# A change to a kernel

A Trainium2 kernel in raw Bass. Each change is traced through the code before it is run; then its result is given, and at the end why.

## The inputs

The reference program's inputs, by name, type and shape:

~~~text
x: float32 [2048, 256]
adj: int32 [2048, 2048]
L0_gnn_W: float32 [256, 256]
L1_gnn_W_nb: float32 [256, 256]
L1_gnn_b_nb: float32 [256]
L1_gnn_W_line: float32 [256, 256]
L1_gnn_b_line: float32 [256]
L2_gnn_W: float32 [256, 256]
L2_gnn_attn: float32 [512, 1]
L3_gnn_WQ: float32 [256, 256]
L3_gnn_WK: float32 [256, 256]
L3_gnn_WV: float32 [256, 256]
L3_gnn_we: float32 [1, 32]
L3_gnn_be: float32 [1]
~~~

## The kernel

This version passes the check below. Parts that the changes do not touch are left out, as marked.

~~~python
from contextlib import ExitStack
import numpy as np
import concourse.bass as bass
from concourse import mybir
ALU = mybir.AluOpType
ACT = mybir.ActivationFunctionType
F32 = mybir.dt.float32
F16 = mybir.dt.float16
BF16 = mybir.dt.bfloat16
F8 = mybir.dt.float8e4
U8 = mybir.dt.uint8
U16 = mybir.dt.uint16
# ... lines 13 to 16 left out
P = 128
N, D, H = 2048, 256, 8
DH = D // H
T = N // P
K = D // P
CH = 512
C = N // CH
TC = CH // P
# ... lines 25 to 27 left out
NEG = -(2.0 ** 120)
# ... lines 29 to 32 left out
UNIT_UP = 2.0 ** 13
E_UP = 2.0 ** 14
UNIT_DOWN = 0.5 / UNIT_UP ** 2
# ... lines 36 to 38 left out
W0, WNB, WLINE, W2, WQ, WK, WV, WS, WE = range(9)
# ... lines 40 to 45 left out
A_XB = A_UB + 4 * N
A_F = A_XB + 4 * N
A_X = A_F + 24576
# ... lines 49 to 51 left out
def adjacency_net(nc, x, adj, weights, attn, b_nb, b_line, we, be, out, stop):
    with ExitStack() as ctx:
        def sb(name, shape, dt):
            return ctx.enter_context(nc.sbuf_tensor(name, shape, dt))
        def sem(name):
            return ctx.enter_context(nc.semaphore(name))
        arena = sb("arena", [P, A_END], U8)
        SIZE = {F32: 4, F16: 2, BF16: 2, F8: 1, U8: 1, U16: 2, I32: 4, U32: 4}
        def at(offset, shape, dt):
            n = SIZE[dt]
            for s in shape:
                n *= s
            a = arena[:, offset:offset + n]
            if dt is not U8:
                a = a.bitcast(dt)
            if len(shape) == 2:
                a = a.rearrange("p (a b) -> p a b", a=shape[0])
            if len(shape) == 3:
                a = a.rearrange("p (a b c) -> p a b c", a=shape[0], b=shape[1])
            if len(shape) == 4:
                a = a.rearrange("p (a b c d) -> p a b c d", a=shape[0], b=shape[1], c=shape[2])
            return a
# ... lines 74 to 77 left out
        xs = at(A_X, [T, D], F32)
# ... lines 79 to 101 left out
        cols = sb("cols", [P, 8, T], F32)
        s12 = sb("s12", [P, T, 2], F32)
        tiny = sb("tiny", [P, 16], F32)
        wmax, wpow, wup, kG, kL, kI = (wsc[:, i, :] for i in range(6))
        veps, std, r2, nbias, nsq, ucol, acol, bcol = (cols[:, i, :] for i in range(8))
        psum = ctx.enter_context(nc.psum_tensor("psum", [P, 8, CH], F32))
# ... lines 108 to 113 left out
        def stage_end(eng, k):
            eng.drain().then_inc(barrier_sem, 1)
            eng.wait_ge(barrier_sem, 5 * k)
# ... lines 117 to 129 left out
        def load_sync(sp):
            with sp.Fori(0, T // 4) as i:
                for b in range(4):
                    sp.wait_ge(bb_ok, i * 4 + b + 1)
                    sp.dma_start(adjb[b], adj_t[:, bass.ds(i * 4 + b, 1), :]).then_inc(adj_ld[b], 16)
            sp.dma_start(xs, x_t).then_inc(x_ld, 16)
        def load_weights(eng):
            for i, w in enumerate(weights):
                eng.dma_start(wraw[:, i], w.rearrange("(k p) o -> p k o", p=P)).then_inc(w_ld, 16)
            a = attn.rearrange("(a d) o -> (o a) d", a=2)
            for i in range(2):
                eng.dma_start(ab[:, i], a[i].partition_broadcast(P)).then_inc(w_ld, 16)
            for i in range(4):
                eng.dma_start(wec[DH * i:DH * i + DH, :], we.rearrange("o d -> d o")).then_inc(w_ld, 16)
            eng.dma_start(bec[:], be.partition_broadcast(P)).then_inc(w_ld, 16)
        def keep_tile(eng, copy, i, b):
            n = i * 4 + b
            eng.wait_ge(bb_ok, n + 5)
            eng.sem_inc(gate if b % 2 == 0 else gate_pool, 1)
            copy(no_edge[:, bass.ds(n, 1), :].rearrange("p a j -> p (a j)"), bb[b % 2]).then_inc(m_ok[b % 2], 1)
        def load_pool(pool):
# ... lines 151 to 158 left out
            nc.gpsimd.tensor_scalar(off_diag[:], ident32[:], -1.0, 1.0, ALU.mult, ALU.add).then_inc(consts_ok, 1)
# ... lines 160 to 164 left out
            pool.sem_inc(m_ok[1], 1)
# ... lines 166 to 168 left out
        def load_tensor(pe):
            pe.wait_ge(consts_ok, 3)
            pe.sem_inc(tp_ok, 2)
# ... lines 172 to 178 left out
        def load_scalar(act):
            load_weights(act)
            act.sem_inc(mt_ok, 2)
            act.sem_inc(m_ok[0], 1)
            def copy(dst, src):
                return act.activation(dst, src, ACT.Copy)
            with act.Fori(0, T // 4) as i:
                for b in range(4):
# ... lines 187 to 189 left out
                    act.sem_inc(gate, 1)
# ... lines 191 to 193 left out
        def load_vector(dve):
# ... lines 195 to 210 left out
            dve.sem_inc(bb_ok, 4)
# ... lines 212 to 245 left out
            dve.wait_ge(consts_ok, 6 + H)
# ... lines 247 to 251 left out
        class Front:
            def __init__(self, name):
# ... lines 254 to 259 left out
                self.post_a = sem(name + "_post_act")
                self.post_v = sem(name + "_post_dve")
                self.a0, self.std_ok = sem(name + "_a"), sem(name + "_std")
            def vector(self, dve):
                dve.wait_ge(x_ld, 16)
                for t in range(T):
                    dve.bn_stats(st6[:, t], xs[:, t]).then_inc(self.stats, 1)
# ... lines 267 to 270 left out
                dve.tensor_scalar(veps, mv[:, :, 1], EPS, None, ALU.add).then_inc(self.stats, 1)
                dve.wait_ge(self.std_ok, 1)
                dve.reciprocal(nsq, std).then_inc(self.stats, 1)
# ... lines 274 to 292 left out
            def scalar(self, act):
# ... lines 294 to 296 left out
                def relu(g):
                    if g >= 2:
                        act.wait_ge(self.split_ok, 2 * (g - 1))
                    for t in range(TC):
                        i = TC * g + t
                        act.activation(h32[g % 2][:, t], xs[:, i], ACT.Relu, scale=r2[:, i:i + 1],
                                       bias=nbias[:, i:i + 1]).then_inc(self.h_ok, 1)
                def turn(g):
# ... lines 305 to 307 left out
                    act.activation(hT[g % 2].rearrange("p a b c -> p (a b c)"), tp(g % 2), ACT.Copy
# ... lines 309 to 321 left out
            def tensor(self, pe):
                def turn(g):
# ... lines 324 to 326 left out
                    for hl in range(2):
                        for k in range(K):
                            for t in range(TC):
                                c = ((hl * K + k) * TC + t) * P
                                last = pe.transpose(tp(g % 2)[:, c:c + P], hn[g % 2][:, hl, t, P * k:P * k + P],
# ... lines 332 to 345 left out
        def product(pe, dst, lhs, rhs):
            n = 0
            for a, b in TERMS:
                for k in range(K):
                    last = pe.matmul(dst, lhs(a, k), rhs(b, k), start=(n == 0), stop=(n == len(TERMS) * K - 1))
                    n += 1
            return last
        def lin_bank(t):
            return psum[:, 4 + t, :]
        def linear_rows(w, n, front):
            def linear(pe, g):
# ... lines 357 to 363 stand in the diff
                return last
            return linear
        gf = at(A_UB, [T, D], F32)
        WhnT = at(A_R3, [2, K, N], F16)
        u_b = at(A_UB, [N], F32)
        whn32 = [at(A_F + 4096 * b, [TC, D], F32) for b in range(2)]
        whn = [at(A_F + 8192 + 4096 * b, [2, TC, D], F16) for b in range(2)]
        junk = at(A_F + 18432, [D], F32)
        l0b_v, l0b_a, l0b_t = sem("l0_unit_rows"), sem("l0_unit_kept"), sem("l0_unit_turned")
        l0n, l0n_a, l0u = sem("l0_norms"), sem("l0_sqrt"), sem("l0_u")
        l0u_a = sem("l0_u_kept")
        def l0_post_act(act, g):
            f = fronts[0]
            act.wait_ge(f.lin_ok, g + 1)
            act.activation(gf[:, TC * g:TC * g + TC], psum[:, 4:8, 0:D], ACT.Copy, scale=G_DOWN).then_inc(f.post_a, 1)
        def l0_post_dve(dve, g):
            f = fronts[0]
            dve.wait_ge(f.post_a, g + 1)
            i = TC * g
            dve.tensor_copy(G[:, i:i + TC, 0, 0:D], gf[:, i:i + TC]).then_inc(f.post_v, 1)
            dve.wait_ge(f.post_v, 2 * g + 1)
            dve.tensor_tensor(G[:, i:i + TC, 1, 0:D], gf[:, i:i + TC], G[:, i:i + TC, 0, 0:D], ALU.subtract
                              ).then_inc(f.post_v, 1)
        def l0_unit_vector(dve):
            for t in range(T):
                dve.wait_ge(l0n, t) if t else None
                dve.tensor_tensor_reduce(junk, gf[:, t], gf[:, t], 1.0, 0.0, ALU.mult, ALU.add, nsq[:, t:t + 1]
# ... lines 391 to 393 left out
            dve.tensor_scalar(tiny[:, 2:3], kG[:, W0:W0 + 1].bitcast(I32), 2.0 ** -23, -127.0, ALU.mult, ALU.add
                              ).then_inc(l0n, 1)
            dve.wait_ge(l0n_a, 2)
            dve.reciprocal(ucol, std).then_inc(l0n, 1)
            dve.wait_ge(l0n, T + 3)
            dve.tensor_scalar(tiny[:, 3:4], tiny[:, 2:3], LN2 / 2, None, ALU.mult).then_inc(l0n, 1)
            dve.wait_ge(l0n, T + 4)
            dve.tensor_scalar(acol, bcol, 0.25, tiny[:, 3:4], ALU.mult, ALU.add).then_inc(l0n, 1)
            dve.wait_ge(l0n, T + 5)
            dve.tensor_scalar(bcol, acol, -0.5 * float(np.log(L0_EPS)), None, ALU.add).then_inc(l0n, 1)
            for g in range(C):
# ... lines 405 to 414 left out
                dve.tensor_tensor(whn[b][:, 1], whn32[b], whn[b][:, 0], ALU.subtract).then_inc(l0b_v, 1)
                dve.wait_ge(l0b_v, 6 * g + 6)
        def l0_unit_tensor(pe):
            for g in range(C):
# ... lines 419 to 421 left out
                for hl in range(2):
                    for k in range(K):
                        for t in range(TC):
                            c = ((hl * K + k) * TC + t) * P
                            last = pe.transpose(tp(g % 2)[:, c:c + P], whn[g % 2][:, hl, t, P * k:P * k + P],
                                                ident16[:])
                last.then_inc(l0b_t, 1)
            for g in range(C):
                if g == 0:
                    pe.wait_ge(fronts[0].post_a, C)
                for t in range(TC):
                    i = TC * g + t
                    last = pe.matmul(psum[:, 4 + g, P * t:P * t + P], acol[:, i:i + 1].to_broadcast([P, P]), ident32[:],
                                     start=True, stop=True)
                last.then_inc(l0u, 1)
        def l0_unit_scalar(act):
            act.wait_ge(l0n, T + 1)
            act.activation(std, veps, ACT.Sqrt).then_inc(l0n_a, 1)
            act.activation(bcol, veps, ACT.Ln).then_inc(l0n_a, 1)
            for g in range(C):
                act.wait_ge(l0b_t, g + 1)
                act.activation(WhnT[:, :, :, CH * g:CH * g + CH], tp(g % 2).rearrange("p (a b c) -> p a b c", a=2, b=K),
                               ACT.Copy).then_inc(l0b_a, 1)
            for g in range(C):
                act.wait_ge(l0u, g + 1)
                act.wait_ge(l0b_v, 6 * C)
                act.activation(u_b[:, CH * g:CH * g + CH], psum[:, 4 + g, :], ACT.Copy).then_inc(l0u_a, 1)
        den = [at(A_F + 2048 * b, [CH], F32) for b in range(2)]
        sim = [at(A_F + 4096 + 2048 * b, [CH], F32) for b in range(2)]
        num = [at(A_F + 8192 + 2048 * b, [CH], F32) for b in range(2)]
        num_hl = [at(A_F + 12288 + 2048 * b, [2, CH], F16) for b in range(3)]
        el_tmp = at(A_F + 18432, [D + 2], F32)
        el_tmp2 = at(A_F + 18432 + 1040, [D], F32)
        el_tmp3 = at(A_F + 18432 + 2064, [D], F32)
        class Attention:
            def __init__(self, name):
                self.scores = sem(name + "_scores")
                self.den = sem(name + "_den")
                self.rec = sem(name + "_rec")
                self.sim = sem(name + "_sim")
                self.num = sem(name + "_num")
                self.hi = sem(name + "_hi")
                self.lo = sem(name + "_lo")
                self.summed = sem(name + "_summed")
                self.taken = sem(name + "_taken")
                self.ep = sem(name + "_epilogue")
# ... lines 468 to 481 stand in the diff
            last.then_inc(A.summed, 1)
        def l0_tensor(pe):
            A = A0
            pe.sem_inc(A.scores, 3)
            pe.sem_inc(A.summed, 3)
            with pe.Fori(0, C) as c:
                def scores(j):
                    pe.wait_ge(A.sim, c * T + j + 1)
                    dst = psum[:, S_BANK[j % 3], :]
                    pe.matmul(dst, ident[:], no_edge_T[:, j, bass.ds(c * CH, CH)], start=True, stop=False)
                    m = 0
                    for a, b in TERMS:
                        for k in range(K):
                            m += 1
                            last = pe.matmul(dst, WhnT[:, a, k, P * j:P * j + P], WhnT[:, b, k, bass.ds(c * CH, CH)],
                                             start=False, stop=(m == 3 * K))
# ... lines 498 to 500 left out
                for j in range(T):
                    if j + 2 < T:
                        scores(j + 2)
                    av_step(pe, A, c, j)
        def l0_scalar(act):
            A = A0
            act.sem_inc(A.den, 3)
            act.sem_inc(A.num, 3)
            act.sem_inc(A.hi, 3)
            with act.Fori(0, C) as c:
                def den_(j):
                    act.wait_ge(A.sim, c * T + j + 2)
                    act.sem_inc(gate, 1)
                    act.activation(den[j % 2], u_b[:, bass.ds(c * CH, CH)], ACT.Tanh, bias=bcol[:, j:j + 1]
                                   ).then_inc(A.den, 1)
                den_(0)
                den_(1)
                for j in range(T):
                    n = c * T + j
                    act.wait_ge(A.sim, n + 4)
                    act.wait_ge(A.lo, n + 2)
                    act.activation(num[j % 2], sim[j % 2], ACT.Exp, scale=UNIT_DOWN).then_inc(A.num, 1)
                    act.wait_ge(A.summed, n + 1)
                    act.activation(num_hl[j % 3][:, 0], sim[j % 2], ACT.Exp, scale=UNIT_DOWN).then_inc(A.hi, 1)
                    if j + 2 < T:
                        den_(j + 2)
        def l0_vector(dve):
            A = A0
            dve.sem_inc(A.sim, 3)
            dve.sem_inc(A.lo, 3)
            dve.sem_inc(A.taken, 1)
            dve.sem_inc(A.ep, 1)
            with dve.Fori(0, C) as c:
                def lo_(j):
                    n = c * T + j
                    dve.wait_ge(A.hi, n + 4)
                    dve.tensor_tensor(num_hl[j % 3][:, 1], num[j % 2], num_hl[j % 3][:, 0], ALU.subtract
                                      ).then_inc(A.lo, 1)
                for j in range(T):
                    n = c * T + j
                    dve.wait_ge(A.den, n + 4)
                    dve.wait_ge(A.scores, n + 4)
                    dve.wait_ge(A.hi, n + 2)
                    dve.scalar_tensor_tensor(sim[j % 2], den[j % 2], ABOVE_ONE, psum[:, S_BANK[j % 3], :],
                                             ALU.add, ALU.mult).then_inc(A.sim, 1)
                    if j >= 1:
                        lo_(j - 1)
                lo_(T - 1)
                dve.wait_ge(A.summed, c * T + T + 3)
                for t in range(TC):
                    o = psum[:, t, :]
                    k0 = 3 * t
                    dve.wait_ge(A.ep, c * 12 + k0 + 1)
                    dve.reciprocal(tiny[:, 0:1], o[:, D:D + 1]).then_inc(A.ep, 1)
                    dve.wait_ge(A.ep, c * 12 + k0 + 2)
                    dve.tensor_scalar(tiny[:, 1:2], tiny[:, 0:1], kG[:, W0:W0 + 1], None, ALU.mult).then_inc(A.ep, 1)
                    dve.wait_ge(A.ep, c * 12 + k0 + 3)
                    x_i = xs[:, bass.ds(c * TC + t, 1), :].rearrange("p a d -> p (a d)")
                    last = dve.scalar_tensor_tensor(x_i, o[:, 0:D], tiny[:, 1:2], x_i, ALU.mult, ALU.add
                                                    ).then_inc(A.ep, 1)
                dve.wait_ge(A.ep, c * 12 + 13)
                dve.sem_inc(A.taken, 1)
        class Spread:
            def __init__(self, name, bank):
                self.bank, self.out, self.kept = bank, sem(name + "_out"), sem(name + "_kept")
            def tensor(self, pe, col):
                for g in range(C):
                    for t in range(TC):
                        last = pe.matmul(psum[:, self.bank + g, P * t:P * t + P],
                                         col(TC * g + t).to_broadcast([P, P]), ident32[:], start=True, stop=True)
                    last.then_inc(self.out, 1)
            def scalar(self, act, dst):
                for g in range(C):
                    act.wait_ge(self.out, g + 1)
                    act.activation(dst[:, CH * g:CH * g + CH], psum[:, self.bank + g, :], ACT.Copy
                                   ).then_inc(self.kept, 1)
        gfb = [at(A_UB + 4096 * b, [TC, D], F32) for b in range(2)]
        zline = at(A_XB, [TC, D], F32)
        b_rows = at(A_XB + 4096, [2, D], F32)
        z_t = at(A_XB + 6144, [D], F32)
        b_ld = sem("bias_loaded")
        def l1_load(sp):
            sp.dma_start(b_rows[:, 0], b_nb.partition_broadcast(P)).then_inc(b_ld, 16)
            sp.dma_start(b_rows[:, 1], b_line.partition_broadcast(P)).then_inc(b_ld, 16)
        def split_post_act(i):
            def post(act, g):
                f = fronts[i]
                act.wait_ge(f.lin_ok, g + 1)
                if g >= 2:
                    act.wait_ge(f.post_v, f.per_v * (g - 1))
                act.activation(gfb[g % 2], psum[:, 4:8, 0:D], ACT.Copy, scale=G_DOWN).then_inc(f.post_a, 1)
                if i == 2:
                    act.activation(s12[:, TC * g:TC * g + TC, :], psum[:, 4:8, D:D + 2], ACT.Identity,
                                   scale=kL[:, WS:WS + 1]).then_inc(f.post_a, 1)
            return post
        def split_post_dve(i):
# ... lines 597 to 618 stand in the diff
        keep = [at(A_R3 + 4096 * b, [N], BF16) for b in range(2)]
        keepT = [at(A_R3 + 8192 + 4096 * b, [T, P], BF16) for b in range(2)]
        cap = at(A_UB, [N], BF16)
        e_ok, run_ok, keep_ok = sem("l1_edges"), sem("l1_count"), sem("l1_keep")
        kt_ok, ktc_ok, agg_ok = sem("l1_keep_turned"), sem("l1_keepT"), sem("l1_summed")
        l1_c, l1_share, l1_out = sem("l1_consts"), sem("l1_share"), sem("l1_out")
        rate, some = ucol, std
        def need(eng, s, v):
            if not isinstance(v, int) or v > 0:
                eng.wait_ge(s, v)
        def has(n, delay):
            return not isinstance(n, int) or 0 <= n - delay < T
        def l1_steps(eng, step):
            for n in range(4):
                step(n, n % 2)
            with eng.Fori(2, T // 2) as i:
# ... lines 635 to 638 left out
        def l1_scalar(act):
            def step(n, b):
                if has(n, 0):
                    need(act, run_ok, n - 1)
                    act.sem_inc(gate, 1)
                    act.activation(edge[b], no_edge[:, bass.ds(n, 1), :].rearrange("p a j -> p (a j)"), ACT.Copy,
                                   scale=-1.0, bias=1.0).then_inc(e_ok, 1)
                if has(n, 1):
                    need(act, kt_ok, n)
                    need(act, agg_ok, n - 2)
                    act.activation(keepT[1 - b].rearrange("p j i -> p (j i)"), tp(1 - b, BF16), ACT.Copy
                                   ).then_inc(ktc_ok, 1)
            l1_steps(act, step)
        def l1_vector(dve):
            def step(n, b):
                total = run[b][:, N:N + 1]
                if has(n, 0):
# ... lines 656 to 658 left out
                    dve.tensor_tensor_scan(run[b][:, 1:N + 1], edge[b], cap, 0.0, ALU.add, ALU.min
                                           ).then_inc(run_ok, 1)
                if has(n, 3):
# ... lines 662 to 664 left out
                    dve.scalar_tensor_tensor(z_t, psum[:, 5 - b, 0:D], rate[:, bass.ds(n - 3, 1)], b_rows[:, 0],
                                             ALU.mult, ALU.add).then_inc(l1_out, 1)
                if has(n, 0):
                    need(dve, run_ok, n + 1)
                    dve.tensor_scalar(tiny[:, 0:1], total, 1.0, None, ALU.max).then_inc(l1_share, 1)
# ... lines 670 to 672 left out
                if has(n, 0):
                    need(dve, l1_share, n * 4 + 1)
                    dve.reciprocal(tiny[:, 1:2], tiny[:, 0:1]).then_inc(l1_share, 1)
                if has(n, 3):
                    x_i = xs[:, bass.ds(n - 3, 1), :].rearrange("p a d -> p (a d)")
# ... lines 678 to 680 left out
                if has(n, 0):
# ... lines 682 to 684 left out
                    dve.tensor_scalar(some[:, bass.ds(n, 1)], total, 1.0, None, ALU.min).then_inc(l1_share, 1)
# ... lines 686 to 698 left out
        def l1_tensor(pe):
            def step(n, b):
# ... lines 701 to 707 left out
                if has(n, 2):
                    need(pe, ktc_ok, n - 1)
                    need(pe, l1_out, n * 3 - 11)
                    for j in range(T):
                        for hl in range(2):
                            last = pe.matmul(psum[:, 4 + b, 0:D], keepT[b][:, j], G[:, j, hl, 0:D],
                                             start=(j == 0 and hl == 0), stop=(j == T - 1 and hl == 1))
                    last.then_inc(agg_ok, 1)
            l1_steps(pe, step)
        s2_b = at(A_UB, [N], F32)
        a_b = at(A_R3, [N], F32)
        b_b = at(A_R3 + 8192, [N], F32)
        colsum = at(A_XB, [D + 2], F32)
        mneg = [at(A_F + 4096 * b, [N], BF16) for b in range(2)]
        mjunk = [at(A_F + 8192 * (b + 1), [N], F32) for b in range(2)]
        mxcol, s2fifth, empty = nsq, r2, nbias
# ... lines 724 to 726 left out
        def l2_pre_vector(dve):
            dve.wait_ge(spread_s2.kept, C)
            for t in range(T):
# ... lines 730 to 732 left out
                dve.tensor_tensor_reduce(mjunk[t % 2], mneg[t % 2], s2_b, 1.0, 2 * NEG, ALU.add, ALU.max,
# ... lines 734 to 741 left out
            step(dve.tensor_tensor(acol, s1, mxcol, ALU.add))
            step(dve.scalar_tensor_tensor(bcol, acol, 0.2, acol, ALU.mult, ALU.max))
            step(dve.tensor_tensor(acol, s1, bcol, ALU.subtract))
            step(dve.scalar_tensor_tensor(bcol, s1, 0.2, bcol, ALU.mult, ALU.subtract))
            step(dve.tensor_scalar(empty, mxcol, 0.5 * NEG, None, ALU.is_lt))
            step(dve.tensor_scalar(s2fifth, s12[:, :, 1], 0.2, None, ALU.mult))
        def l2_pre_tensor(pe):
            spread_s2.tensor(pe, lambda i: s12[:, i, 1:2])
            for j in range(T):
                for hl in range(2):
                    last = pe.matmul(psum[:, 0, 0:D + 1], ones16[:], G[:, j, hl, 0:D + 1],
                                     start=(j == 0 and hl == 0), stop=(j == T - 1 and hl == 1))
            last.then_inc(cs_ok, 1)
            pe.wait_ge(spread_s2.kept, C)
# ... lines 756 to 759 left out
        def l2_pre_scalar(act):
            spread_s2.scalar(act, s2_b)
            for t in range(T):
                if t >= 2:
                    act.wait_ge(mx_ok, t - 1)
                act.activation(mneg[t % 2], no_edge[:, t], ACT.Copy, scale=NEG).then_inc(mneg_ok, 1)
            act.wait_ge(cs_ok, 1)
            act.activation(colsum[:, 0:D + 1], psum[:, 0, 0:D + 1], ACT.Copy).then_inc(csk_ok, 1)
            spread_a.scalar(act, a_b)
            spread_b.scalar(act, b_b)
# ... lines 770 to 783 stand in the diff
                    act.activation(den[j % 2], b_b[:, bass.ds(c * CH, CH)], ACT.Identity, bias=s2fifth[:, j:j + 1]
                                   ).then_inc(A.den, 1)
                fifth(0)
                fifth(1)
                for j in range(T):
                    n = c * T + j
                    act.wait_ge(A.sim, n + 4)
                    act.wait_ge(A.lo, n + 2)
                    act.activation(num[j % 2], sim[j % 2], ACT.Exp).then_inc(A.num, 1)
                    act.wait_ge(A.num, n + 4)
                    act.wait_ge(A.summed, n + 1)
# ... lines 795 to 810 stand in the diff
                    dve.scalar_tensor_tensor(num_hl[j % 3][:, 1], num[j % 2], E_UP, num_hl[j % 3][:, 0], ALU.mult,
                                             ALU.subtract).then_inc(A.lo, 1)
                for j in range(T):
                    n = c * T + j
                    dve.wait_ge(A.den, n + 4)
                    dve.wait_ge(A.num, n + 2)
                    dve.scalar_tensor_tensor(sim[j % 2], a_b[:, bass.ds(c * CH, CH)], s12[:, j, 1:2], den[j % 2],
                                             ALU.add, ALU.max).then_inc(A.rec, 1)
                    dve.wait_ge(A.rec, n + 4)
                    dve.tensor_tensor(sim[j % 2], sim[j % 2],
                                      no_edge_T[:, j, bass.ds(c * CH, CH)], ALU.add
# ... lines 822 to 854 stand in the diff
        k4 = at(A_K4, [H, N], F16)
        q_lin = sem("f3_qk_linear")
        vf = zline
        def l3_linear(pe, g):
            f = fronts[3]
            if g >= 1:
                pe.wait_ge(f.post_a, 3 * g)
            for w, bank in ((wsq, 4), (wsk, 6)):
                for d in range(K):
                    last = product(pe, psum[:, bank + d, :], lambda hl, k: w[:, hl, k, P * d:P * d + P],
                                   lambda hl, k: hT[g % 2][:, hl, k])
            last.then_inc(q_lin, 1)
            pe.wait_ge(f.post_a, 3 * g + 1)
            for t in range(TC):
                last = product(pe, psum[:, 4 + t // 2, D * (t % 2):D * (t % 2) + D],
                               lambda hl, k: hT[g % 2][:, hl, k, P * t:P * t + P], lambda hl, k: wsv[:, hl, k])
            return last
        def l3_post_act(act, g):
            f = fronts[3]
            act.wait_ge(q_lin, g + 1)
            if g >= 1:
                act.wait_ge(f.post_v, 6 * g)
            act.activation(gfb[0].rearrange("p t d -> p (t d)"), psum[:, 4:6, :].rearrange("p a b -> p (a b)"),
                           ACT.Copy, scale=-G_DOWN).then_inc(f.post_a, 1)
            act.activation(gfb[1].rearrange("p t d -> p (t d)"), psum[:, 6:8, :].rearrange("p a b -> p (a b)"),
                           ACT.Identity, scale=sc[:, 5:6], bias=wec[:, 0:1]).then_inc(f.post_a, 1)
            act.wait_ge(f.lin_ok, g + 1)
            act.activation(vf.rearrange("p t d -> p (t d)"), psum[:, 4:6, :].rearrange("p a b -> p (a b)"),
                           ACT.Copy, scale=G_DOWN).then_inc(f.post_a, 1)
        def l3_post_dve(dve, g):
            f = fronts[3]
            r = TC * g
            for i, (src, dst) in enumerate((
                    (gfb[0].rearrange("p t d -> p (t d)").rearrange("p (a b) -> p a b", a=K),
                     lambda hl: q_c[:, :, hl, CH * g:CH * g + CH]),
                    (gfb[1].rearrange("p t d -> p (t d)").rearrange("p (a b) -> p a b", a=K),
                     lambda hl: k_c[:, :, hl, CH * g:CH * g + CH]),
                    (vf, lambda hl: G[:, r:r + TC, hl, 0:D]))):
                dve.wait_ge(f.post_a, 3 * g + i + 1)
                dve.tensor_copy(dst(0), src).then_inc(f.post_v, 1)
                dve.wait_ge(f.post_v, 6 * g + 2 * i + 1)
# ... lines 896 to 919 stand in the diff
        HB = 2 * CH
        SLOTS = [(0, 0)] + [s for h in range(1, H) for s in ((h, 0), (h - 1, 1))] + [(H - 1, 1)]
        FIRST, SECOND = ({h: SLOTS.index((h, q)) for h in range(H)} for q in range(2))
        m3 = [at(A_F + 8192 * b, [N], F32) for b in range(2)]
        hb = [at(A_F + 16384 + 4096 * b, [T, P], U16) for b in range(2)]
        bits = at(A_W, [N], U16)
        x_in = [at(A_W + 4096 + 1024 * b, [D], F32) for b in range(2)]
        res = [at(A_W + 6144 + 1024 * b, [D], F32) for b in range(2)]
        o_hi = at(A_W + 8192, [D], F32)
        ms = [at(o, [N], F32) for o in (A_X, A_X + 8192, A_W + 9216)]
        picks = [at(A_SG + 16384 * b, [H, N], F8) for b in range(2)]
# ... lines 931 to 936 left out
        row_min = sb("row_min", [P, 2, H], F32)
# ... lines 938 to 940 left out
        def steps(eng, step):
            step(0, 0, 0)
            step(1, 0, 1)
            with eng.Fori(1, T // 2 - 1) as i:
# ... lines 945 to 950 left out
        def l3_tensor(pe):
            def step(n, k, par):
                def scores(s):
                    h, q = SLOTS[s]
                    buf = (s + PS_OFF[par]) % 3
                    if isinstance(n, int) and n == 0 and q == 0 and h == H // 2:
                        pe.wait_ge(lay_late, 16 * 4)
# ... lines 958 to 962 left out
                    for c in range(2):
                        last = pe.matmul(psum[:, 2 * buf + c, :], q4[:, h, bass.ds(n * P, P)],
                                         k4[:, h, HB * q + CH * c:HB * q + CH * c + CH], start=True, stop=True)
                    last.then_inc(sc_ok, 1)
                def pack(g):
                    need(pe, sg_ok, n * 8)
                    need(pe, pe_ok, n * 4 - 4 + g)
                    pe.sem_inc(gate_t, 1)
                    for kb in range(TC):
                        for h in range(H):
                            j = TC * g + kb
                            c = P * kb
                            last = pe.matmul(psum[:, 6, c:c + P], picks[1 - par][:, h, P * j:P * j + P],
                                             head_bit[:, h], start=(h == 0), stop=(h == H - 1))
                    last.then_inc(pk_ok, 1)
                def values(d, h):
# ... lines 979 to 981 left out
                    for j in range(T):
                        last = pe.matmul(psum[:, 7, 64 * h:64 * h + 64], hb[h % 2][:, j].bitcast(F16),
                                         G[:, j, :, DH * h:DH * h + DH], start=(j == 0), stop=(j == T - 1))
                    last.then_inc(av_ok, 1)
                for s in range(16):
                    if has(n, 0):
                        scores(s)
                    for h in range(H):
                        if PE_VALUES[h] == 16 + s and has(n, 2):
                            values(2, h)
                    for g in range(C):
                        if PE_PACK[g] == s and has(n, 1):
                            pack(g)
# ... lines 995 to 1001 stand in the diff
        def l3_vector(dve):
            def step(n, k, par):
                def scan(s):
                    h, q = SLOTS[s]
                    buf = (s + PS_OFF[par]) % 3
                    need(dve, sc_ok, n * 16 + s + 1)
                    if q == 0:
                        if h >= 3:
# ... lines 1010 to 1017 left out
                    dve.sem_inc(gate_v, 1)
                    part = slice(HB * q, HB * q + HB)
                    dve.tensor_tensor_reduce(ms[ms_of(par, h)][:, part],
                                             psum[:, 2 * buf:2 * buf + 2, :].rearrange("p a b -> p (a b)"),
                                             m3[par][:, part], 1.0, -0.5 * NEG if q == 0 else row_min[:, 0, h:h + 1],
                                             ALU.add, ALU.min, row_min[:, q, h:h + 1]).then_inc(tt_ok, 1)
# ... lines 1024 to 1028 left out
                def take():
                    need(dve, oa_ok, n - 1)
                    lo = psum[:, 7, :].rearrange("p (h a d) -> p h a d", h=H, a=2)[:, :, 1, :]
                    dve.scalar_tensor_tensor(o_hi.rearrange("p (h d) -> p h d", h=H), lo, sc[:, 6:7],
                                             o_hi.rearrange("p (h d) -> p h d", h=H), ALU.mult, ALU.add
                                             ).then_inc(od_ok, 1)
                def add_x():
# ... lines 1036 to 1038 left out
                    dve.tensor_tensor(res[par], o_hi, x_in[par], ALU.add).then_inc(od_ok, 1)
                for s in range(16):
# ... lines 1041 to 1046 left out
                    for h in range(H):
# ... lines 1048 to 1051 left out
            dve.tensor_scalar(sc[:, 6:7], kG[:, WV:WV + 1], 1.0 / 16, None, ALU.mult).then_inc(l3c, 1)
            dve.tensor_scalar(sc[:, 7:8], bec[:], -1.0, None, ALU.mult).then_inc(l3c, 1)
            dve.wait_ge(l3c, 2)
            dve.sem_inc(od_ok, 4)
            steps(dve, step)
        l3c = sem("l3_const")
        def l3_scalar(act):
            def step(n, k, par):
                def sign(h):
# ... lines 1061 to 1063 left out
                    act.sem_inc(gate, 1)
                    act.activation(picks[par][:, h], ms[ms_of(par, h)], ACT.Sign, bias=row_min[:, 1, h:h + 1],
                                   scale=-1.0, saturate=False).then_inc(sg_ok, 1)
                def to_bits(g):
                    need(act, pk_ok, n * 4 - 4 + g + 1)
                    need(act, up_ok, n * 8 - 8)
                    act.activation(bits[:, CH * g:CH * g + CH], psum[:, 6, :], ACT.Copy, bias=float(2 ** H - 1)
                                   ).then_inc(pe_ok, 1)
                def mask(m):
                    if m > 1 or not isinstance(m, int):
                        act.wait_ge(tt_ok, m * 16 - 16)
                    act.sem_inc(gate, 1)
                    act.activation(m3[m % 2 if isinstance(m, int) else 1 - par],
                                   no_edge[:, bass.ds(m, 1), :].rearrange("p a j -> p (a j)"), ACT.Identity,
                                   scale=-NEG, bias=sc[:, 7:8]).then_inc(m3_ok, 1)
                if isinstance(n, int) and n == 0:
                    mask(0)
                for h in range(H):
# ... lines 1082 to 1085 left out
                    if h == 1 and has(n, 2):
                        need(act, av_ok, n * 8 - 8)
                        need(act, od_ok, n * 2 - 4 + 4)
                        hi = psum[:, 7, :].rearrange("p (h a d) -> p h a d", h=H, a=2)[:, :, 0, :]
                        act.activation(o_hi.rearrange("p (h d) -> p h d", h=H), hi, ACT.Identity, scale=sc[:, 6:7]
                                       ).then_inc(oa_ok, 1)
                    if h < 4 and has(n, 1):
                        to_bits(h)
            act.wait_ge(l3c, 2)
# ... lines 1095 to 1101 stand in the diff
            with sp.Fori(0, T // 2) as i:
                for par in range(2):
                    n = i * 2 + par
                    sp.wait_ge(od_ok, n * 2 + 2)
                    sp.dma_start(x_in[par], x_save[:, bass.ds(n, 1), :]).then_inc(xt_ld[par], 16)
                    sp.wait_ge(od_ok, n * 2 + 6)
                    sp.dma_start(out_t[:, bass.ds(n, 1), :], res[par]).then_inc(st_ok[par], 16)
            for s in st_ok:
                sp.wait_ge(s, 16 + 16 * (T // 2))
        fronts = {}
        def new_front(i, name, copies, adds_to_x, w, n, pa, pv, linear=None):
            f = Front(name)
            f.copies, f.adds_to_x = copies, adds_to_x
# ... lines 1115 to 1123 left out
        def finish_sync(sp):
            sp.dma_start(out_t, xs).then_inc(x_ld, 16)
            sp.wait_ge(x_ld, 32)
# ... lines 1127 to 1147 left out
        def run_stages(eng, name):
            for k, s in enumerate(stages):
                if name in s:
                    s[name](eng)
                stage_end(eng, k + 1)
        @block.sync
        def _(sp):
            run_stages(sp, "sync")
# ... lines 1156 to 1169 left out
def kernel(**inputs):
# ... lines 1171 to 1175 left out
    def given(name, array):
        arrays[name] = np.ascontiguousarray(array)
        return nc.dram_tensor(name, array.shape, mybir.dt.from_np(array.dtype), kind="ExternalInput").ap()
# ... lines 1179 to 1189 left out
~~~

## The check

Each version is built for the chip and then run in the instruction-level simulator with its race detector on. The run must end, and the outputs must be finite and agree with the reference within bounds. A version can fail by a data race, a semaphore race, a deadlock, NaN or inf, wrong values, a read of memory that it has not written, or a refusal by the build. The simulator fills memory that was never written with NaN and refuses most reads of bytes that still belong to an earlier tile. The race detector takes semaphore waits and drains, with what follows from them, as order. Queue order serves between TensorE's matmuls and transposes, except in the row-tile case below; on another engine it does not order a compute instruction's write after an earlier compute instruction's read, whatever the distance. It also counts as data races, when nothing orders them, two engines on one PSUM bank and 32-partition quadrant, reads included; two matmuls from different row tiles of one tiling mode into one bank and quadrant; and two Pool instructions in which different Q7 cores both read or both write the same 16 partitions, the cores being counted from each operand's start partition. A wait on an engine's compute instruction covers its earlier compute instructions. Most reads of SBUF or PSUM bytes last written under another tensor's name are refused, padding included.

## Change 1, to the kernel above

~~~diff
--- before.py
+++ after.py
@@ -357,7 +357,7 @@
                 if g >= 1:
                     pe.wait_ge(front().post_a, front().copies * g)
                     if front().adds_to_x:
-                        pe.wait_ge(front().post_v, front().adds_to_x * g)
+                        pe.wait_ge(front().post_v, 8 * g - 4)
                 for t in range(TC):
                     last = product(pe, lin_bank(t)[:, 0:n], lambda hl, k: hT[g % 2][:, hl, k, P * t:P * t + P],
                                    lambda hl, k: w[:, hl, k, 0:n])
@@ -468,14 +468,14 @@
                 self.ep_a = sem(name + "_elu")
         A0 = Attention("l0")
         S_BANK = (4, 5, 6)
-        def av_step(pe, A, c, j):
+        def av_step(pe, A, c, j, bank=0):
             n = c * T + j
             pe.wait_ge(A.lo, n + 4)
             if j == 0:
                 pe.wait_ge(A.taken, c + 1)
             e = num_hl[j % 3]
             for t in range(TC):
-                o = psum[:, t, 0:D + 1]
+                o = psum[:, bank + t, 0:D + 1]
                 pe.matmul(o, e[:, 0, P * t:P * t + P], G[:, j, 0, 0:D + 1], start=(j == 0), stop=False)
                 pe.matmul(o, e[:, 0, P * t:P * t + P], G[:, j, 1, 0:D + 1], start=False, stop=False)
                 last = pe.matmul(o, e[:, 1, P * t:P * t + P], G[:, j, 0, 0:D + 1], start=False, stop=(j == T - 1))
@@ -597,22 +597,24 @@
             def post(dve, g):
                 f = fronts[i]
                 n, r = f.per_v * g, TC * g
+                if i == 1:
+                    if g == 0:
+                        dve.wait_ge(b_ld, 32)
+                    dve.wait_ge(f.post_a, g + 1)
+                    for t in range(TC):
+                        dve.scalar_tensor_tensor(zline[:, t], psum[:, 4 + t, D:2 * D], kL[:, WLINE:WLINE + 1],
+                                                 b_rows[:, 1], ALU.mult, ALU.add).then_inc(f.post_v, 1)
+                    n += TC
                 dve.wait_ge(f.post_a, f.copies * g + 1)
                 dve.tensor_copy(G[:, r:r + TC, 0, 0:D], gfb[g % 2]).then_inc(f.post_v, 1)
                 dve.wait_ge(f.post_v, n + 1)
                 dve.tensor_tensor(G[:, r:r + TC, 1, 0:D], gfb[g % 2], G[:, r:r + TC, 0, 0:D], ALU.subtract
                                   ).then_inc(f.post_v, 1)
                 if i == 1:
-                    if g == 0:
-                        dve.wait_ge(b_ld, 32)
-                    for t in range(TC):
-                        dve.scalar_tensor_tensor(zline[:, t], psum[:, 4 + t, D:2 * D], kL[:, WLINE:WLINE + 1],
-                                                 b_rows[:, 1], ALU.mult, ALU.add).then_inc(f.post_v, 1)
-                    dve.wait_ge(f.post_v, n + 6)
                     dve.scalar_tensor_tensor(zline, zline, 0.01, zline, ALU.mult, ALU.max).then_inc(f.post_v, 1)
-                    dve.wait_ge(f.post_v, n + 7)
+                    dve.wait_ge(f.post_v, n + 3)
                     dve.tensor_tensor(xs[:, r:r + TC], xs[:, r:r + TC], zline, ALU.add).then_inc(f.post_v, 1)
-                    dve.wait_ge(f.post_v, n + 8)
+                    dve.wait_ge(f.post_v, n + 4)
             return post
         edge = [at(A_F + 4096 * b, [N], BF16) for b in range(2)]
         run = [at(A_F + 8192 + 4112 * b, [N + 2], BF16) for b in range(2)]
@@ -770,14 +772,15 @@
         A2 = Attention("l2")
         def l2_tensor(pe):
             pe.sem_inc(A2.summed, 3)
-            with pe.Fori(0, C) as c:
-                for j in range(T):
-                    av_step(pe, A2, c, j)
+            with pe.Fori(0, C // 2) as i:
+                for half in range(2):
+                    for j in range(T):
+                        av_step(pe, A2, i * 2 + half, j, 4 * half)
         def l2_scalar(act):
             A = A2
             for s in (A.den, A.num, A.hi):
                 act.sem_inc(s, 3)
-            with act.Fori(0, C) as c:
+            def chunk(c, half):
                 def fifth(j):
                     act.wait_ge(A.rec, c * T + j + 2)
                     act.sem_inc(gate, 1)
@@ -795,16 +798,57 @@
                     act.activation(num_hl[j % 3][:, 0], num[j % 2], ACT.Copy, scale=E_UP).then_inc(A.hi, 1)
                     if j + 2 < T:
                         fifth(j + 2)
-                for t in range(TC):
-                    act.wait_ge(A.ep, c * 7 * TC + t * 7 + 7)
-                    act.activation(el_tmp3, el_tmp2, ACT.Exp).then_inc(A.ep_a, 1)
+                    if half >= 0 and j % 4 == 3:
+                        elu(c * TC - TC + j // 4)
+            def elu(i):
+                act.wait_ge(A.ep, i * 7 + 7)
+                act.activation(el_tmp3, el_tmp2, ACT.Exp).then_inc(A.ep_a, 1)
+            l2_chunks(act, chunk)
+            for t in range(TC):
+                elu(T - TC + t)
+        def l2_chunks(eng, chunk):
+            chunk(0, -1)
+            chunk(1, 1)
+            with eng.Fori(1, C // 2) as i:
+                chunk(i * 2, 0)
+                chunk(i * 2 + 1, 1)
         def l2_vector(dve):
             A = A2
             for s in (A.rec, A.sim, A.lo):
                 dve.sem_inc(s, 3)
-            dve.sem_inc(A.taken, 1)
+            dve.sem_inc(A.taken, 2)
             dve.sem_inc(A.ep, 2)
-            with dve.Fori(0, C) as c:
+            def finish(i, t, bank):
+                o = psum[:, bank + t, 0:D + 1]
+                k0 = i * 7 + 2
+                x_i = xs[:, bass.ds(i, 1), :].rearrange("p a d -> p (a d)")
+                def a():
+                    dve.wait_ge(A.ep, k0)
+                    dve.scalar_tensor_tensor(el_tmp[:, 0:D + 1], colsum[:, 0:D + 1], empty[:, bass.ds(i, 1)], o,
+                                             ALU.mult, ALU.add).then_inc(A.ep, 1)
+                    if t == TC - 1:
+                        dve.wait_ge(A.ep, k0 + 1)
+                        dve.sem_inc(A.taken, 1)
+                    dve.wait_ge(A.ep, k0 + 1)
+                    dve.reciprocal(tiny[:, 0:1], el_tmp[:, D:D + 1]).then_inc(A.ep, 1)
+                def b():
+                    dve.wait_ge(A.ep, k0 + 2)
+                    dve.tensor_scalar(tiny[:, 1:2], tiny[:, 0:1], kG[:, W2:W2 + 1], None, ALU.mult).then_inc(A.ep, 1)
+                    dve.wait_ge(A.ep, k0 + 3)
+                    dve.tensor_scalar(el_tmp[:, 0:D], el_tmp[:, 0:D], tiny[:, 1:2], None, ALU.mult
+                                      ).then_inc(A.ep, 1)
+                def c():
+                    dve.wait_ge(A.ep, k0 + 4)
+                    dve.tensor_scalar(el_tmp2, el_tmp[:, 0:D], 0.0, None, ALU.min).then_inc(A.ep, 1)
+                    dve.wait_ge(A.ep, k0 + 5)
+                    dve.scalar_tensor_tensor(el_tmp[:, 0:D], el_tmp[:, 0:D], 0.0, x_i, ALU.max, ALU.add
+                                             ).then_inc(A.ep, 1)
+                def d():
+                    dve.wait_ge(A.ep, k0 + 6)
+                    dve.wait_ge(A.ep_a, i + 1)
+                    dve.scalar_tensor_tensor(x_i, el_tmp3, -1.0, el_tmp[:, 0:D], ALU.add, ALU.add).then_inc(A.ep, 1)
+                return a, b, c, d
+            def chunk(c, half):
                 def lo_(j):
                     n = c * T + j
                     dve.wait_ge(A.hi, n + 4)
@@ -822,33 +866,22 @@
                                       ).then_inc(A.sim, 1)
                     if j >= 1:
                         lo_(j - 1)
+                    if half >= 0:
+                        if j == 0:
+                            dve.wait_ge(A.summed, c * T + 3)
+                        parts = finish(c * TC - TC + j // 4, j // 4, 4 * (1 - half))
+                        if j % 4 < 3:
+                            if j % 4 == 0 and j:
+                                finish(c * TC - TC + j // 4 - 1, j // 4 - 1, 4 * (1 - half))[3]()
+                            parts[j % 4]()
                 lo_(T - 1)
-                dve.wait_ge(A.summed, c * T + T + 3)
-                for t in range(TC):
-                    o = psum[:, t, 0:D + 1]
-                    k0 = c * 7 * TC + t * 7 + 2
-                    i = c * TC + t
-                    dve.wait_ge(A.ep, k0)
-                    dve.scalar_tensor_tensor(el_tmp[:, 0:D + 1], colsum[:, 0:D + 1], empty[:, bass.ds(i, 1)], o,
-                                             ALU.mult, ALU.add).then_inc(A.ep, 1)
-                    dve.wait_ge(A.ep, k0 + 1)
-                    dve.reciprocal(tiny[:, 0:1], el_tmp[:, D:D + 1]).then_inc(A.ep, 1)
-                    dve.wait_ge(A.ep, k0 + 2)
-                    dve.tensor_scalar(tiny[:, 1:2], tiny[:, 0:1], kG[:, W2:W2 + 1], None, ALU.mult).then_inc(A.ep, 1)
-                    dve.wait_ge(A.ep, k0 + 3)
-                    dve.tensor_scalar(el_tmp[:, 0:D], el_tmp[:, 0:D], tiny[:, 1:2], None, ALU.mult
-                                      ).then_inc(A.ep, 1)
-                    dve.wait_ge(A.ep, k0 + 4)
-                    dve.tensor_scalar(el_tmp2, el_tmp[:, 0:D], 0.0, None, ALU.min).then_inc(A.ep, 1)
-                    dve.wait_ge(A.ep, k0 + 5)
-                    dve.scalar_tensor_tensor(el_tmp[:, 0:D], el_tmp[:, 0:D], 0.0, xs[:, bass.ds(i, 1), :].rearrange(
-                        "p a d -> p (a d)"), ALU.max, ALU.add).then_inc(A.ep, 1)
-                    dve.wait_ge(A.ep, k0 + 6)
-                    dve.wait_ge(A.ep_a, i + 1)
-                    dve.scalar_tensor_tensor(xs[:, bass.ds(i, 1), :].rearrange("p a d -> p (a d)"), el_tmp3, -1.0,
-                                             el_tmp[:, 0:D], ALU.add, ALU.add).then_inc(A.ep, 1)
-                dve.wait_ge(A.ep, c * 7 * TC + 7 * TC + 2)
-                dve.sem_inc(A.taken, 1)
+                if half >= 0:
+                    finish(c * TC - 1, TC - 1, 4 * (1 - half))[3]()
+            l2_chunks(dve, chunk)
+            dve.wait_ge(A.summed, C * T + 3)
+            for t in range(TC):
+                for part in finish(T - TC + t, t, 4):
+                    part()
         q_c = at(A_SG, [K, 2, N], F16)
         k_c = at(A_SG + 16384, [K, 2, N], F16)
         q4 = at(A_R3, [H, N], F16)
@@ -896,24 +929,24 @@
                 dve.tensor_tensor(dst(1), src, dst(0), ALU.subtract).then_inc(f.post_v, 1)
         x_save = nc.dram_tensor("x_save", (N, D), F32, kind="Internal").ap().rearrange("(t p) d -> p t d", p=P)
         lay_ld, lay_late, xs_ld = sem("l3_rows_laid"), sem("l3_rows_laid_late"), sem("l3_x_saved")
-        qk_dram = nc.dram_tensor("qk_rows", (2, K, 2, P, N), F16, kind="Internal").ap()
+        qk_dram = nc.dram_tensor("qk_rows", (2, 2, K * P, N), F16, kind="Internal").ap()
         qk_saved = sem("l3_qk_saved")
-        def rows_of_heads(eng, dst, which, k, r, hl, cols, done):
-            eng.dma_start(dst[DH * r:DH * r + DH, 4 * k:4 * k + 4, cols],
-                          qk_dram[which, k, hl, :, cols].rearrange("(h p) c -> p h c", p=DH)).then_inc(done, 16)
+        def rows_of_heads(eng, dst, which, h0, h1, r, hl, cols, done):
+            eng.dma_start(dst[DH * r:DH * r + DH, h0:h1, cols],
+                          qk_dram[which, hl, DH * h0:DH * h1, cols].rearrange("(h p) c -> p h c", p=DH)
+                          ).then_inc(done, 16)
         def l3_lay_sync(sp):
             for g in range(C):
                 cols = slice(CH * g, CH * g + CH)
                 for i, c in ((1, k_c), (0, q_c)):
                     sp.wait_ge(fronts[3].post_v, 6 * g + (2, 4)[i])
                     for k in range(K):
-                        sp.dma_start(qk_dram[i, k, :, :, cols].rearrange("l p c -> p l c"), c[:, k, :, cols]
+                        sp.dma_start(qk_dram[i, :, P * k:P * k + P, cols].rearrange("l p c -> p l c"), c[:, k, :, cols]
                                      ).then_inc(qk_saved, 16)
                 sp.wait_ge(qk_saved, 16 * 4 * (g + 1))
                 for r in range(4):
-                    rows_of_heads(sp, q4, 0, 0, r, r // 2, cols, lay_ld)
-                    for k in range(K):
-                        rows_of_heads(sp, k4, 1, k, r, r % 2, cols, lay_ld)
+                    rows_of_heads(sp, q4, 0, 0, H // 2, r, r // 2, cols, lay_ld)
+                    rows_of_heads(sp, k4, 1, 0, H, r, r % 2, cols, lay_ld)
                 if g == 0:
                     sp.dma_start(x_save, xs).then_inc(xs_ld, 16)
             sp.wait_ge(xs_ld, 16)
@@ -995,7 +1028,7 @@
                     for h in range(H):
                         if PE_VALUES[h] == s and has(n, 1):
                             values(1, h)
-            pe.wait_ge(lay_ld, 16 * 12 * C)
+            pe.wait_ge(lay_ld, 16 * 8 * C)
             steps(pe, step)
         PE_PACK, PE_VALUES = (4, 7, 9, 11), (14, 15, 16, 17, 18, 18, 19, 20)
         DVE_UNPACK, DVE_TAKE, ACT_MASK = (11, 12, 13, 14, 15, 15, 16, 17), 6, 5
@@ -1095,7 +1128,7 @@
             steps(act, step)
         def l3_sync(sp):
             for r in range(4):
-                rows_of_heads(sp, q4, 0, 1, r, r // 2, slice(0, N), lay_late)
+                rows_of_heads(sp, q4, 0, H // 2, H, r, r // 2, slice(0, N), lay_late)
             sp.wait_ge(lay_late, 16 * 4)
             for s in st_ok:
                 sp.sem_inc(s, 16)
~~~

### Trace

**1. Hunks, in order.**
- `linear_rows`: the PE wait on `post_v` becomes `8 * g - 4`. It guards PSUM banks 4-7.
- `av_step`: new `bank=0`. The output is `psum[:, bank + t, 0:D + 1]`.
- `split_post_dve`, i == 1: the four `zline` products move in front of the `G` copy. Later `post_v` thresholds change.
- `l2_tensor`: chunks alternate banks 0-3 and 4-7.
- `l2_scalar`: the ELU moves from each chunk's end into the next chunk, at `j % 4 == 3`.
- `l2_vector`: `taken` starts at 2. The epilogue `finish` is spread over the next chunk, and the end-of-chunk wait on `summed` goes.
- `qk_dram` becomes (2, 2, 256, N). `rows_of_heads` takes a head range, and the `lay_ld` total becomes 16 * 8 * C.

**2. Front 1, `post_v` counts.** Round g adds 4 (products), 1 (copy), 1 (subtract), 1 (max), 1 (add), so 8. With `n = 8g + 4`:
- `wait n + 1` = 8g+5, after the copy, so it covers the four products before the in-place max.
- `wait n + 3` = 8g+7, after the max.
- `wait n + 4` = 8g+8, after the add.

For g = 0 the values are 5, 7, 8; for g = 3 they are 29, 31, 32. The next round's product overwrites `zline` after the closing wait, so that reuse is ordered.

**3. Does PE overwrite banks 4-7 too early?** DVE reads `psum[:, 4 + t, D:2 * D]` in the first four increments of round g-1, which end at 8(g-1)+4 = 8g-4. ACT's read is covered by `front().post_a, front().copies * g`. DVE begins only after `dve.wait_ge(f.post_a, g + 1)`, so ACT and DVE do not share the banks at once either. `gfb[g % 2]` is rewritten after `f.per_v * (g - 1)`, which covers its readers in round g-2. The construction of the fronts is left out; the printed i == 1 post matches 8. `b_rows` is still read after `b_ld` reaches 32. This part holds.

**4. l2 banks and `taken`.** PE at j == 0 waits for `taken` ≥ c+1. The initial 2 lets chunks 0 and 1 go to banks 0-3 and 4-7. Chunk 2 needs 3, given after `a()` for t = 3 of chunk 0, past `dve.wait_ge(A.ep, k0 + 1)`. Chunk 3 needs 4, from the finish of chunk 1. In chunk 1 (`half` 1), `4 * (1 - half)` = 0 is chunk 0's set; in chunk 2 (`half` 0) it is 4. The DVE epilogue and PE therefore use different banks, and `dve.wait_ge(A.summed, c * T + 3)` = 19 for c = 1 means that step 15 is complete. The accesses to PSUM are ordered.

**5. `A.ep` counts.** The start is 2 and each row tile adds a 2, b 2, c 2, d 1 = 7. `k0 = 7i + 2` matches, and `elu(i)` waits for 7i+7, which is the min write. For i = 0 the waits are 2, 3, 4, 5, 6, 7, 8; for i = 15, `k0` = 107 and `elu` waits for 112. Tile i's `d()` runs before tile i+1's `a()`, so `el_tmp`, `el_tmp2` and `el_tmp3` are reused in order.

**6. Can the interleaved ELU deadlock?** In chunk 1, DVE's `c()` of tile 4(c-1) stands at j = 2, and ACT's `elu` at j = 3. DVE's `d()` stands at j = 4, after `lo_(3)`. ACT reaches the ELU at j = 3 with `sim` 3 given and no later DVE result needed. DVE at j = 4 needs `den` 4, which ACT issued at j = 2. The cycle does not close. The last tiles use `elu(T - TC + t)` against the DVE tail, and those counts agree.

**7. What went with the removed blocks?** The old DVE chunk ended with `dve.wait_ge(A.summed, c * T + T + 3)`, and the old ACT chunk ended with four waits on `A.ep`, which came after it. Both sat between step 15 of one chunk and step 0 of the next. Which buffers relied on that? `num[j % 2]`, `sim[j % 2]` and `den[j % 2]` alternate evenly since T = 16. `num_hl[j % 3]` does not: 15 % 3 = 0 and the next chunk's j = 0 is also slot 0.

**8. Slot 0 at the first chunk boundary, n = 16.** ACT writes `num_hl[0][:, 0]` by `ACT.Copy, scale=E_UP`. The waits before it are:
- `A.sim` ≥ n + 4 = 20: DVE's sim of n = 16, which also covers `lo_(15)` earlier on DVE.
- `A.lo` ≥ 18: `lo` of 14.
- `A.num` ≥ 20: ACT's own exp.
- `A.summed` ≥ n + 1 = 17: the start is 3 and each PE step adds 1, so 17 means step 13 complete.

PE step 15 reads the same slot through `e = num_hl[j % 3]`, and its completion gives `summed` = 19. None of the four waits requires 18 or 19.

**9. Does another path order it?** DVE's wait for 19 in chunk 1 stands after the `A.sim` increment of j = 0, so it does not hold sim 16 back. Before sim 16, DVE waits only for `A.den` ≥ 20, `A.num` ≥ 18 and its own `A.rec`; `den` comes from `fifth(0)`, gated on `A.rec` ≥ 18. None comes from PE. Chunk 0 has `half = -1`, so ACT runs no ELU there. At the boundary from chunk 1 to 2, ACT's last ELU is for tile 3 of chunk 0 and says nothing about step 31; n = 32 waits for `summed` ≥ 33, which is step 29. The lag therefore repeats at every boundary.

PE and ACT are independent engines, ordered only by semaphores, as the Trainium skill's architecture overview ("The Big Picture") states. PE step 15 starts after `lo_(15)` and reads the high half in eight of its twelve matmuls, while DVE and ACT proceed to n = 16. The read and the overwrite are unordered.

**10. Neighbouring slots.** n = 17, slot 1: last user 13, and the wait for 18 covers 14. n = 18, slot 2: last user 14, and the wait for 19 covers 15. DVE's `lo_(0)` of chunk 1 is issued at j = 1, after DVE's wait for 19, so its half is ordered. Within a chunk, j waits for step j-3, the last user. Only ACT's high-half write at j = 0 is exposed. In l0, DVE still waits for `summed` before the next chunk's sim, which protects the same slot there.

**11. Layer 3 layout.** Row 32h + p of the 256 rows equals the old (k, (h-4k)·32 + p). The loads per g are 4 × (1 + 1) = 8, so 16 * 8 * C = 512 matches. `qk_saved` still gains four DMAs per g. The late load takes heads 4-7, rows 128-255. No fault there.

**12. Weighing.** The front change, bank alternation, ELU counts and DRAM layout hold. The removed end-of-chunk wait leaves PE's read of `num_hl[0]` in step 15 unordered with ACT's write for step 16, whatever the timing. The forecast is a data race in SBUF reported by the race detector in l2, at the first chunk boundary; wrong values would only be its possible consequence.

Verdict before the run: it fails with a data race (chance of passing: 4 in 100).

### Result

The version failed with a data race.

~~~text
RaceCondition: Single-core race (core 0)
WRITE(arena) without proper synchronization with prior op READ(arena) which is PE instruction #3062, but this WRITE is only synchronized with PE instructions through #3048.
Prior Instruction I-6404 :  PE Matmult out=[dt.float32@psum_set:[[4096, 128], [1, 257]]] in=[dt.float16@arena_set+57150:[[103488, 128], [1, 257]], dt.float16@arena_set+79936:[[103488, 128], [1, 128]]] start_tensor_calc=False stop_tensor_calc=False tile_size=(128, 128) tile_position=(0, 0) 
Current Instruction I-3690 : ACT Activation wait:S[l2_summed]>=17 out=[dt.float16@arena_set+79936:[[103488, 128], [1, 512]]] in=[dt.float32@arena_set+38944:[[51744, 128], [1, 512]], 0, 16384, 0] func=ActivationFunctionType.Copy  update:S[l2_hi]++1
~~~

## Trying a fix

Steps 8 and 9 found this. ACT's write at 79936 is `num_hl[0][:, 0]`, waiting `l2_summed` >= 17. PE #3062 is 14 past #3048: one twelve-matmul step plus two, so step 15's second matmul. The repair raises that j = 0 wait to 19, `n + 3`.

~~~diff
--- before.py
+++ after.py
@@ -795,5 +795,5 @@
                     act.activation(num[j % 2], sim[j % 2], ACT.Exp).then_inc(A.num, 1)
                     act.wait_ge(A.num, n + 4)
-                    act.wait_ge(A.summed, n + 1)
+                    act.wait_ge(A.summed, n + (3 if j == 0 else 1))
                     act.activation(num_hl[j % 3][:, 0], num[j % 2], ACT.Copy, scale=E_UP).then_inc(A.hi, 1)
                     if j + 2 < T:
~~~

At j = 0 ACT now waits until every step of the previous chunk is complete, so slot 0 is free at all three boundaries. Chunk 0 asks for 3, the initial count. No cycle arises: PE step 15 needs `lo_(15)`, issued before the next chunk, and `taken` already given. Slots 1 and 2 are ordered as step 10 counted. The remaining risk is a second fault in the front, the spread epilogue or left-out lines; the printed counts agree. Chance of passing: 88 in 100.

The patched version passed the check.

The run confirms that the raised wait removes the reported race; the patched version was not run on a chip. The patch cures the fault: 19 is 3 + 16, exactly what step 15 gives. It gives up, at the three chunk boundaries, the overlap of ACT's high-half copy with PE's last two steps of the previous chunk. The interleaved epilogue and the alternating banks stay. No hunk was tested alone.

## Why change 1 failed

A steady-state wait covers a slot's last user only while the slot is not reused sooner than the distance the wait was set for. Here the slot index restarts with j, so the distance is three steps within a chunk; across a boundary it is one step for slot 0 and four for slots 1 and 2. Before the change, `dve.wait_ge(A.summed, c * T + T + 3)` stood before the next chunk's `sim`, which ACT awaits.

The rule comes from the code; the Trainium skill's architecture overview says engines synchronize only through semaphores, so a chip could multiply overwritten weights (not run).

The trace in hindsight. Steps 8 and 9 decided it and hold when recounted, as does step 10: n = 17 and n = 18 are covered, and only the high half at j = 0 is exposed. Step 3 rested on the front construction, which is left out. The patched version's pass settles its doubts and those on bank alternation, ELU order and the DRAM layout for the simulator only, since that version keeps those lines.

To carry over. When an end-of-chunk epilogue and its waits move into the next chunk, check each ring buffer whose slot index restarts per chunk: if the slot count does not divide the trip count, some slot is reused sooner at the boundary, and a wait set exactly for the steady-state distance does not cover that slot's last user unless another wait does.
